# A change to a kernel

A Trainium2 kernel in raw Bass. Each change is traced through the code before it is run; then its result is given, and at the end why.

## The inputs

From the reference program:

~~~python
kernel_name = 'mk_decoder_preln_d1_seqx_r4_a85ea0'
~~~

The reference program's inputs, by name, type and shape:

~~~text
x: float32 [16, 128, 256]
ctx_1024: float32 [16, 128, 256]
L0_attn_Wq: float32 [256, 1024]
L0_attn_Wk: float32 [256, 1024]
L0_attn_Wv: float32 [256, 1024]
L0_attn_Wr: float32 [1024, 256]
L0_xattn_w_q: float32 [256, 1024]
L0_xattn_w_k: float32 [256, 1024]
L0_xattn_w_v: float32 [256, 1024]
L0_xattn_w_o: float32 [1024, 256]
L0_ffn_w_in: float32 [1024, 256]
L0_ffn_w_out: float32 [256, 512]
L0_ffn_w1: float32 [1024, 256]
L0_ffn_w2: float32 [8, 256, 512]
L0_ffn_wg: float32 [2, 256]
L0_ffn_we: float32 [8, 256]
L0_ffn_gb: float32 [2]
L0_ffn_eb: float32 [8]
~~~

## The kernel

This version passes the check below. Parts that the changes do not touch are left out, as marked.

~~~python
from contextlib import ExitStack
import concourse.bass as bass
from concourse import mybir
F32 = mybir.dt.float32
F32R = mybir.dt.float32r
BF16 = mybir.dt.bfloat16
ACT = mybir.ActivationFunctionType
ALU = mybir.AluOpType
AX = mybir.AxisListType
P = 128
B, S, D = 16, 128, 256
HEADS, HD = 16, 64
INNER = HEADS * HD
HID = 512
GROUPS, PER_GROUP = 2, 4
NE = GROUPS * PER_GROUP
NG = GROUPS + NE
TOP_K = 2
EPS = 1e-5
LARGE = 3e38
MASK = -50.0
SCALE = HD ** -0.5
TPG = 4
GT = TPG * P
NGRP = B // TPG
KT = D // P
PAIRS = HEADS // 2
HT = HID // P
HALF = HEADS // 2
CHUNK = KT * INNER
STAGES = 3
FIN = 2
OUTS = NE // 2 + 1
def build(nc, x, ctxT, wq, wk, wv, wr, xq, xk, xv, xr, w1, win, wout, w2, wgate, bgate, out):
    ctx = ExitStack()
    with ctx:
        def sem(name):
            return ctx.enter_context(nc.semaphore(name))
        def sb(name, shape, dt=F32, stack=ctx):
            return stack.enter_context(nc.sbuf_tensor(name, shape, dt))
        def ps(name):
            return ctx.enter_context(nc.psum_tensor(name, [P, 2, 512], F32))
        xres = sb("xres", [P, B, D])
        stage = sb("stage", [P, STAGES, CHUNK])
        ident = sb("ident", [P, P])
# ... lines 46 to 55 left out
        psS, psW, psT, psA = ps("psS"), ps("psW"), ps("psT"), ps("psA")
# ... lines 57 to 60 left out
        w_hi, w_lo, w_lo_pool = sem("w_hi"), sem("w_lo"), sem("w_lo_pool")
# ... lines 62 to 81 left out
        def flat(ap):
            return ap.rearrange("p a b -> p (a b)")
        def rows(g):
            return xres[:, bass.ds(g * TPG, TPG), :]
        def row_tile(g, t):
            return flat(xres[:, bass.ds(g * TPG + t, 1), :])
        def product(o, lhs, rhs, start, stop, **kw):
            (lh, ll), (rh, rl) = lhs, rhs
            nc.tensor.matmul(o, lh, rl, start=start, stop=False, **kw)
            nc.tensor.matmul(o, lh, rh, start=False, stop=False, **kw)
            return nc.tensor.matmul(o, ll, rh, start=False, stop=stop, **kw)
        def ln_stats(dve, g, row_g):
            for t in range(TPG):
                nc.vector.bn_stats(bnst[:, t, :], row_tile(row_g, t)).then_inc(bn_done, 1)
            dve.wait_ge(bn_done, (g + 1) * TPG)
            dve.sem_inc(bn_seen, 1)
            for t in range(TPG):
                nc.vector.bn_aggr(mv[:, t, :], bnst[:, t, :]).then_inc(mv_done, 1)
        def ln_rows(dve, g, row_g):
            dve.wait_ge(rstd_done, g + 1)
            if not (isinstance(g, int) and g == 0):
                dve.wait_ge(zT_mm, g * KT)
            for t in range(TPG):
                nc.vector.tensor_scalar(z[:, t, :], row_tile(row_g, t), mv[:, t, 0:1], rstd[:, t:t + 1],
                                        ALU.subtract, ALU.mult).then_inc(z_done, 1)
        def ln_scale(pool, g):
            pool.wait_ge(mv_done, (g + 1) * TPG)
            nc.gpsimd.tensor_tensor(veps[:], mv[:, :, 1], eps[:], ALU.add).then_inc(eps_done, 1)
            pool.wait_ge(eps_done, g + 1)
            nc.gpsimd.tensor_tensor(rstd[:], veps[:], mhalf[:], ALU.pow).then_inc(rstd_done, 1)
        def ln_rows_pool(pool, g, row_g, tiles):
            if 0 in tiles:
                pool.wait_ge(rstd_done, g + 1)
                pool.wait_ge(zT_mm, g * KT)
                pool.sem_inc(rstd_seen, 1)
            for t in tiles:
                nc.gpsimd.tensor_tensor(z[:, t, :], row_tile(row_g, t), mv[:, t, 0:1].broadcast_to([P, D]),
                                        ALU.subtract).then_inc(z_centred, 1)
            pool.wait_ge(z_centred, g * TPG + tiles[-1] + 1 - TPG)
            for t in tiles:
                nc.gpsimd.tensor_tensor(z[:, t, :], z[:, t, :], rstd[:, t:t + 1].broadcast_to([P, D]),
                                        ALU.mult).then_inc(z_done, 1)
        def z_transposes(pe, g, banks):
            pe.wait_ge(z_done, (g + 1) * TPG)
            for k in range(KT):
                for t in range(TPG):
                    mm = nc.tensor.transpose(banks[:, k, t * P:(t + 1) * P], z[:, t, k * P:(k + 1) * P], ident[:])
                mm.then_inc(zT_mm, 1)
        def z_split_hi(act, g, banks):
            for k in range(KT):
                act.wait_ge(zT_mm, g * KT + k + 1)
                nc.scalar.activation(zhi[:, k, :], banks[:, k, :], ACT.Copy).then_inc(z_hi, 1)
        def z_split_lo(dve, g, banks):
            for k in range(KT):
                dve.wait_ge(z_hi, g * KT + k + 1)
                nc.vector.tensor_tensor(zlo[:, k, :], banks[:, k, :], zhi[:, k, :].bitcast(F32),
                                        ALU.subtract).then_inc(z_lo, 1)
        def residual(dve, G, sub):
            dve.wait_ge(proj_mm, (G + 1) * PAIRS)
            for i in range(2):
                half = flat(xres[:, bass.ds((G - sub * NGRP) * TPG + 2 * i, 2), :])
                r = nc.vector.tensor_tensor(half, psA[:, i, :], half, ALU.add)
            r.then_inc(res_done, 1)
        L0 = 2 * NGRP
        MT = 2 * HT
        AB = [psS[:, 0, :], psS[:, 1, :], psW[:, 0, :], psW[:, 1, :]]
        def gate_logits(pe, g):
            pe.wait_ge(z_lo, (g + L0 + 1) * KT)
            for k in range(KT):
                mm = product(AB[2][0:NG, :], (gws[0][:, k, :], gws[1][:, k, :]), (zhi[:, k, :], zlo[:, k, :]),
                             k == 0, k == KT - 1)
            mm.then_inc(gate_mm, 1)
        def hidden_half(ws, m, half, k):
            c = slice(half * HID + (m % HT) * P, half * HID + (m % HT + 1) * P)
            return product(AB[2 * (m % 2) + half], (ws[0][:, k, c], ws[1][:, k, c]),
                           (zhi[:, k, :], zlo[:, k, :]), k == 0, k == KT - 1)
        w1s = [sb(f"w1_{n}", [P, KT, 2 * HID], F32R) for n in ("hi", "lo")]
        graw = sb("graw", [P, KT, NG])
        gbias = sb("gbias", [NG, 1])
        gws = [sb(f"gw_{n}", [P, KT, NG], F32R) for n in ("hi", "lo")]
        def piece(n, shape):
            return stage[:, n % STAGES, 0:shape[1] * shape[2]].rearrange("p (a b) -> p a b", a=shape[1])
        def load(sp, n, src):
            if n >= STAGES:
                sp.wait_ge(w_lo, n - STAGES + 1)
            sp.dma_start(piece(n, src.shape), src).then_inc(stage_in[n % STAGES], 16)
        def weights_hi(act, n, dst, scale=1.0):
            act.wait_ge(stage_in[n % STAGES], 16 * (n // STAGES + 1))
            nc.scalar.activation(dst, piece(n, dst.shape), ACT.Copy, scale=scale).then_inc(w_hi, 1)
        def weights_lo(dve, n, dst, hi, scale=1.0):
            dve.wait_ge(w_hi, n + 1)
            nc.vector.scalar_tensor_tensor(dst, piece(n, dst.shape), scale, hi.bitcast(F32),
                                           ALU.mult, ALU.subtract).then_inc(w_lo, 1)
        def k_rows(w):
            return w.rearrange("(k p) n -> p k n", p=P)
        w2_rows = w2.rearrange("(k p) (e n) -> k p e n", p=P, e=NE)
        att = ExitStack()
        with att:
            def ab(name, shape, dt=F32):
                return sb(name, shape, dt, att)
            wh = [ab(f"w{n}_hi", [P, KT, INNER], F32R) for n in "qkv"]
            wl = [ab(f"w{n}_lo", [P, KT, INNER], F32R) for n in "qkv"]
# ... lines 184 to 197 left out
            Q, K, V = 0, 1, 2
            HC, HP = INNER // 2, PAIRS // 2
            lower, upper = slice(0, HC), slice(HC, INNER)
            def columns(w, src, c, scale):
                return (k_rows(src)[:, :, c], wh[w][:, :, c], wl[w][:, :, c], scale)
            def pairs_(src, r):
                return (k_rows(src)[:, r, :], wo_hi[:, r, :], wo_lo[:, r, :], 1.0)
            pieces = [columns(Q, wq, lower, -SCALE), columns(K, wk, lower, 1.0), columns(V, wv, lower, 1.0),
                       columns(V, wv, upper, 1.0), columns(Q, wq, upper, -SCALE), columns(K, wk, upper, 1.0),
                       pairs_(wr, slice(0, PAIRS))]
            N_SELF = len(pieces)
            pieces += [columns(Q, xq, lower, -SCALE), columns(K, xk, lower, 1.0),
                       columns(V, xv, lower, 1.0), columns(V, xv, upper, 1.0), pairs_(xr, slice(0, HP)),
                       columns(Q, xq, upper, -SCALE), columns(K, xk, upper, 1.0), pairs_(xr, slice(HP, PAIRS))]
            N_ATT = len(pieces)
            pieces += [(k_rows(w1)[:, :, c], w1s[0][:, :, c], w1s[1][:, :, c], 1.0) for c in (lower, upper)]
            late_sources = [k_rows(win)] + [w2_rows[k] for k in range(HT)] + [k_rows(wout)]
            SWAPS = {(0, 0): (4, 5), (0, 1): (6,),
                     (NGRP - 1, 3): (7,), (NGRP - 1, 4): (8, 9), (NGRP - 1, 5): (10,), (NGRP - 1, 7): (11,),
                     (NGRP, 0): (12,), (NGRP, 1): (13, 14), (2 * NGRP - 1, 2): (15,), (2 * NGRP - 1, 3): (16,)}
            assert len(pieces) == 17
            STEPS = 2 * NGRP * PAIRS
            GATE_AT = (2 * NGRP - 1, 4)
            N_CONST = 6
            heads_ = [slice(h * HD, (h + 1) * HD) for h in range(2)]
            def banks(ps_):
                return flat(ps_[:]).rearrange("p (b h q) -> p b h q", b=TPG, h=2)
            def swaps(G, j):
                return SWAPS.get((G, j), ()) if isinstance(G, int) else ()
            block = att.enter_context(nc.Block())
            @block.sync
            def _(sp):
                xv_ = x.rearrange("(g t p) d -> g p t d", p=P, t=TPG)
                sp.dma_start(xres[:, 0:TPG, :], xv_[0]).then_inc(x_in[0], 16)
                for n in range(STAGES):
                    load(sp, n, pieces[n][0])
                ctx_v = ctxT.rearrange("(k p) t -> p k t", p=P)
                sp.dma_start(graw[:], k_rows(wgate)).then_inc(gate_in, 16)
                sp.dma_start(gbias[:], bgate).then_inc(gate_in, 16)
                for n in range(STAGES, N_SELF):
                    load(sp, n, pieces[n][0])
                for g in range(1, NGRP):
                    sp.dma_start(xres[:, g * TPG:(g + 1) * TPG, :], xv_[g]).then_inc(x_in[g], 16)
                sp.dma_start(craw, ctx_v[:, :, 0:GT]).then_inc(ctx_in, 16)
                for n in range(N_SELF, N_ATT):
                    load(sp, n, pieces[n][0])
                for g in range(1, NGRP):
                    sp.wait_ge(c_lo, g)
                    sp.dma_start(craw, ctx_v[:, :, g * GT:(g + 1) * GT]).then_inc(ctx_in, 16)
                sp.wait_ge(c_lo, NGRP)
                for n in range(N_ATT, len(pieces)):
                    load(sp, n, pieces[n][0])
                for i in range(STAGES):
                    load(sp, len(pieces) + i, late_sources[i])
            @block.gpsimd
            def _(pool):
                nc.gpsimd.memset(ident[:], 0.0).then_inc(zeroed, 1)
                nc.gpsimd.memset(mask[:], 0.0).then_inc(zeroed, 1)
                nc.gpsimd.memset(mhalf[:], -0.5).then_inc(consts, 1)
                nc.gpsimd.memset(eps[:], EPS).then_inc(consts, 1)
                for t in kd:
                    nc.gpsimd.memset(t[:].bitcast(F32), 0.0).then_inc(consts, 1)
                pool.wait_ge(zeroed, 2)
                nc.gpsimd.affine_select(out=ident[:], in_=ident[:], compare_op=ALU.not_equal, fill=1.0, base=0,
                                        pattern=[[-1, P]], channel_multiplier=1).then_inc(consts, 1)
                nc.gpsimd.affine_select(out=mask[:], in_=mask[:], compare_op=ALU.is_ge, fill=-MASK, base=0,
                                        pattern=[[-1, P]], channel_multiplier=1).then_inc(consts, 1)
                pool.wait_ge(consts, N_CONST)
                def step(G, j, after):
                    s = G * PAIRS + j
                    for i in range(2):
                        pool.wait_ge(recip_done, 2 * s + i + 1)
                        r = slice(i * TPG, (i + 1) * TPG)
                        nc.gpsimd.tensor_tensor(prob[:, r, :], prob[:, r, :],
                                                rsum[:, r].unsqueeze(2).broadcast_to([P, TPG, P]),
                                                ALU.mult).then_inc(prob_done, 1)
                        if (i, j) == (0, PAIRS - 2) and after == 1:
                            pool.wait_ge(c_hi, G + 2 - NGRP)
                            nc.gpsimd.tensor_tensor(flat(clo[:]), flat(craw), flat(chi[:]).bitcast(F32),
                                                    ALU.subtract).then_inc(c_lo, 1)
                    if j == 2:
                        ln_scale(pool, G + 1)
                    if j in (3, 4):
                        ln_rows_pool(pool, G + 1, G + 1 - after * NGRP, range((j - 3) * 2, (j - 3) * 2 + 2))
                ln_scale(pool, 0)
                with pool.Fori(0, NGRP - 1) as G:
                    for j in range(PAIRS):
                        step(G, j, 0)
                for j in range(PAIRS):
                    step(NGRP - 1, j, 1)
                with pool.Fori(NGRP, 2 * NGRP - 1) as G:
                    for j in range(PAIRS):
                        step(G, j, 1)
                for j in range(PAIRS):
                    step(2 * NGRP - 1, j, 2)
            @block.scalar
            def _(act):
                act.preload_act_table(ACT.Exp)
                def split_context(cg):
                    act.wait_ge(ctx_in, (cg + 1) * 16)
                    nc.scalar.activation(flat(chi[:]), flat(craw), ACT.Copy).then_inc(c_hi, 1)
                def qk_split(G, j):
                    n = G * PAIRS + j
                    act.wait_ge(qk_mm, 2 * n + 1)
                    nc.scalar.activation(q[0][:], psW[:, Q, :], ACT.Copy).then_inc(q_hi, 1)
                    act.wait_ge(qk_mm, 2 * n + 2)
                    for h, r in enumerate(heads_):
                        nc.scalar.activation(kd[0][r, :, h, :], psW[r, K, :].rearrange("p (b k) -> p b k", b=TPG),
                                             ACT.Copy).then_inc(k_hi, 1)
                def v_split(G, half, t, bank):
                    act.wait_ge(v_mm, G * 2 * TPG + half * TPG + t + 1)
                    nc.scalar.activation(v[0][:, t, half * HC:(half + 1) * HC], psW[:, bank, :], ACT.Copy).then_inc(v_hi, 1)
                def pT_split(s):
                    for i in range(2):
                        act.wait_ge(pT_mm, 2 * s + i - 1)
                        nc.scalar.activation(pT[0][:, i, :], psT[:, i, :], ACT.Copy).then_inc(pT_hi, 1)
                def oT_split(s, parity, i):
                    act.wait_ge(oT_mm, 2 * s + i - 1)
                    b = slice(2 * i, 2 * i + 2)
                    for h, r in enumerate(heads_):
                        nc.scalar.activation(oT[0][r, parity, b, :], banks(psT)[r, b, h, :], ACT.Copy).then_inc(oT_hi, 1)
                def step(G, j, after, first=False):
                    s = G * PAIRS + j
                    if not first:
                        pT_split(s)
                    for i in range(2):
                        act.wait_ge(min_done, 2 * s + i + 1)
                        if not first:
                            act.wait_ge(pT_mm, 2 * s + i - 1)
                        for n in range(i * TPG, (i + 1) * TPG):
                            e = nc.scalar.activation(prob[:, n, :], flat(psS[:])[:, n * P:(n + 1) * P], ACT.Exp,
                                                     bias=nmin[:, n:n + 1], scale=-1.0, accum_out=psum_[:, n:n + 1])
                        e.then_inc(exp_done, 1)
                        if i == 0 and (j + 1 < PAIRS or after < 2):
                            qk_split(G, j + 1)
                            if j == PAIRS - 2 and after == 1:
                                split_context(G + 1 - NGRP)
                        if not first:
                            oT_split(s, (j + 1) % 2, i)
                    if j < TPG:
                        v_split(G, 1, j, 0)
                    if j == PAIRS - 2:
                        z_split_hi(act, G + 1, psW)
                    if j == PAIRS - 1 and after < 2:
                        for t in range(TPG):
                            v_split(G + 1, 0, t, t % 2)
                    for n in swaps(G, j):
                        if n == N_ATT - 1:
                            act.wait_ge(proj_mm, NGRP * PAIRS)
                        _, hi, _, scale = pieces[n]
                        weights_hi(act, n, hi, scale)
                    if isinstance(G, int) and (G, j) == GATE_AT:
                        act.wait_ge(gate_in, 32)
                        nc.scalar.activation(gws[0][:], graw[:], ACT.Copy).then_inc(g_hi, 1)
                def first_hi(n):
                    weights_hi(act, n, pieces[n][1], pieces[n][3])
                first_hi(Q)
                z_split_hi(act, 0, psW)
# ... lines 356 to 384 left out
            def _(dve):
                def qk_split(G, j):
                    n = G * PAIRS + j
                    dve.wait_ge(q_hi, n + 1)
                    nc.vector.tensor_tensor(q[1][:], psW[:, Q, :], q[0][:].bitcast(F32), ALU.subtract).then_inc(q_lo, 1)
                    for h, r in enumerate(heads_):
                        dve.wait_ge(k_hi, 2 * n + h + 1)
                        nc.vector.tensor_tensor(kd[1][r, :, h, :], psW[r, K, :].rearrange("p (b k) -> p b k", b=TPG),
                                                kd[0][r, :, h, :].bitcast(F32), ALU.subtract).then_inc(k_lo, 1)
                def v_split(G, half, t, bank):
                    dve.wait_ge(v_hi, G * 2 * TPG + half * TPG + t + 1)
                    c = slice(half * HC, (half + 1) * HC)
                    nc.vector.tensor_tensor(v[1][:, t, c], psW[:, bank, :], v[0][:, t, c].bitcast(F32),
                                            ALU.subtract).then_inc(v_lo, 1)
                def pT_split(s):
                    for i in range(2):
                        dve.wait_ge(pT_hi, 2 * s + i - 1)
                        nc.vector.tensor_tensor(pT[1][:, i, :], psT[:, i, :], pT[0][:, i, :].bitcast(F32),
                                                ALU.subtract).then_inc(pT_lo, 1)
                def oT_split(s, parity, i):
                    b = slice(2 * i, 2 * i + 2)
                    for h, r in enumerate(heads_):
                        dve.wait_ge(oT_hi, 4 * s - 3 + 2 * i + h)
                        nc.vector.tensor_tensor(oT[1][r, parity, b, :], banks(psT)[r, b, h, :],
                                                oT[0][r, parity, b, :].bitcast(F32), ALU.subtract).then_inc(oT_lo, 1)
                def step(G, j, after, causal=True, first=False, sub=0):
                    s = G * PAIRS + j
                    row_g = G + 1 - after * NGRP
                    for i in range(2):
                        dve.wait_ge(s_mm, 2 * s + i + 1)
                        r = slice(i * TPG, (i + 1) * TPG)
                        if causal:
                            dve.sem_inc(s_seen, 1)
                            for n in range(TPG):
                                sc = psS[:, i, n * P:(n + 1) * P]
                                m = nc.vector.tensor_tensor_reduce(sc, sc, mask[:], 1.0, LARGE, ALU.add, ALU.min,
                                                                   nmin[:, i * TPG + n:i * TPG + n + 1])
                        else:
                            m = nc.vector.tensor_reduce(nmin[:, r], psS[:, i, :].rearrange("p (n k) -> p n k", k=P),
                                                        AX.X, ALU.min)
                        m.then_inc(min_done, 1)
                    if not first:
                        pT_split(s)
                    if j == 2:
                        if after:
                            dve.wait_ge(res_done, (G + 2 - NGRP if isinstance(G, int) else NGRP) + 1)
                        ln_stats(dve, G + 1, row_g)
                    for i in range(2):
                        dve.wait_ge(exp_done, 2 * s + i + 1)
                        r = slice(i * TPG, (i + 1) * TPG)
                        nc.vector.reciprocal(rsum[:, r], psum_[:, r]).then_inc(recip_done, 1)
                        if i == 0 and (j + 1 < PAIRS or after < 2):
                            qk_split(G, j + 1)
                        if not first:
                            oT_split(s, (j + 1) % 2, i)
                    if j == 1 and not (isinstance(G, int) and G == 0):
                        residual(dve, G - 1, sub)
                    if j < TPG:
                        v_split(G, 1, j, 0)
                    if j == PAIRS - 2:
                        z_split_lo(dve, G + 1, psW)
                    if j == PAIRS - 1 and after < 2:
                        for t in range(TPG):
                            v_split(G + 1, 0, t, t % 2)
                    for n in swaps(G, j):
                        _, hi, lo, scale = pieces[n]
                        weights_lo(dve, n, lo, hi, scale)
                    if isinstance(G, int) and (G, j) == GATE_AT:
                        dve.wait_ge(g_hi, 1)
                        nc.vector.tensor_tensor(gws[1][:], graw[:], gws[0][:].bitcast(F32),
                                                ALU.subtract).then_inc(g_lo, 1)
                def first_lo(n):
                    weights_lo(dve, n, pieces[n][2], pieces[n][1], pieces[n][3])
                dve.sem_inc(res_done, 1)
                dve.wait_ge(x_in[0], 16)
# ... lines 460 to 490 left out
                pT_split(STEPS)
                for i in range(2):
                    oT_split(STEPS, 1, i)
            @block.tensor
            def _(pe):
                pe.wait_ge(consts, N_CONST)
                def qk_project(sub, G, j):
                    jj = j % PAIRS
                    sources = [(zhi, zlo), (chi, clo) if sub == 1 else (zhi, zlo)]
                    if jj == 0:
                        g = G + j // PAIRS
                        pe.wait_ge(z_lo, (g + 1) * KT)
                    if jj % HP == 0:
                        pe.wait_ge(w_lo, (11 if jj == 0 else 14) if sub == 1 else (1 if jj == 0 else 6))
                    if j == 1:
                        pe.wait_ge(v_lo, G * 2 * TPG + TPG)
                    elif 2 <= j <= TPG + 1:
                        pe.wait_ge(v_lo, G * 2 * TPG + TPG + j - 1)
                    for n, (hi, lo) in enumerate(sources):
                        if n == K and jj == 0:
                            if sub == 1:
                                pe.wait_ge(c_lo, g + 1 - NGRP)
                            else:
                                pe.wait_ge(w_lo, 2)
                        for k in range(KT):
                            c = slice(jj * P, (jj + 1) * P)
                            mm = product(psW[:, n, :], (wh[n][:, k, c], wl[n][:, k, c]), (hi[:, k, :], lo[:, k, :]),
                                         k == 0, k == KT - 1)
                        mm.then_inc(qk_mm, 1)
                def v_project(sub, half, t, bank):
                    hi, lo = (chi, clo) if sub == 1 else (zhi, zlo)
                    c = slice(half * HALF * HD, (half + 1) * HALF * HD)
                    r = slice(t * P, (t + 1) * P)
                    for k in range(KT):
                        mm = product(psW[:, bank, :], (hi[:, k, r], lo[:, k, r]), (wh[V][:, k, c], wl[V][:, k, c]),
                                     k == 0, k == KT - 1)
                    mm.then_inc(v_mm, 1)
                def v_first_half(sub, G):
                    for t in range(TPG):
                        if t < 2:
                            pe.wait_ge((q_lo, k_lo)[t], (t + 1) * (G * PAIRS + 1))
                        else:
                            pe.wait_ge(v_lo, G * 2 * TPG + t - 1)
                        v_project(sub, 0, t, t % 2)
                def scores(s, first=False):
                    pe.wait_ge(q_lo, s + 1)
# ... lines 537 to 546 left out
                def p_transposes(s, first=False):
                    for i in range(2):
                        pe.wait_ge(prob_done, 2 * s + i - 1)
                        if not first:
                            pe.wait_ge(oT_lo, 4 * s - 6 + 2 * i)
                        for n in range(TPG):
                            mm = nc.tensor.transpose(psT[:, i, n * P:(n + 1) * P], prob[:, i * TPG + n, :], ident[:])
                        mm.then_inc(pT_mm, 1)
                def weighted_values(s, j):
                    c = slice(j * P, (j + 1) * P)
                    for i in range(2):
                        pe.wait_ge(pT_lo, 2 * s + i - 1)
                        for b in (2 * i, 2 * i + 1):
                            r = slice((b % 2) * D, (b % 2 + 1) * D)
                            mm = product(psT[:, i, r], tuple(t[:, b, c] for t in v), tuple(t[:, i, r] for t in pT),
                                         True, True, skip_group_check=True)
                        mm.then_inc(oT_mm, 1)
                def out_project(j, parity):
                    for t in range(TPG):
                        mm = product(psA[:, t // 2, (t % 2) * D:(t % 2 + 1) * D], tuple(o[:, parity, t, :] for o in oT),
                                     (wo_hi[:, j, :], wo_lo[:, j, :]), j == 0 and t % 2 == 0, j == PAIRS - 1,
                                     skip_group_check=True)
                    mm.then_inc(proj_mm, 1)
                def step(sub, G, j, after, depth=2):
                    s = G * PAIRS + j
                    scores(s, first=depth == 0)
                    if depth > 0:
                        p_transposes(s, first=depth == 1)
                    if j + 1 < PAIRS:
                        qk_project(sub, G, j + 1)
                    elif after < 2:
                        qk_project(after, G, j + 1)
                    else:
                        pe.wait_ge(gate_in, 32)
                        pe.wait_ge(g_lo, 1)
                        gate_logits(pe, 0)
                    if depth > 0:
                        if j == 1:
                            pe.wait_ge(v_lo, G * 2 * TPG + TPG)
                        if j == HP + 1:
                            pe.wait_ge(v_lo, G * 2 * TPG + 2 * TPG)
                        weighted_values(s, (j - 1) % PAIRS)
                    if depth > 1:
                        if j == 2:
                            pe.wait_ge(res_done, G + 1)
                            pe.wait_ge(w_lo, 12 if sub == 1 else N_SELF)
                        if j == HP + 2 and sub == 1:
                            pe.wait_ge(w_lo, N_ATT)
                        out_project((j - 2) % PAIRS, j % 2)
                    if j < TPG:
                        pe.wait_ge(q_lo, s + 2)
                        if j == 0:
                            pe.wait_ge(w_lo, 11 if sub == 1 else 4)
                        v_project(sub, 1, j, 0)
                    if j == PAIRS - 2:
                        pe.wait_ge(q_lo, s + 2)
                        pe.wait_ge(k_lo, 2 * (s + 2))
                        z_transposes(pe, G + 1, psW)
                    if j == PAIRS - 1 and after < 2:
                        v_first_half(after, G + 1)
                z_transposes(pe, 0, psW)
                qk_project(0, 0, 0)
                pe.wait_ge(w_lo, 3)
                v_first_half(0, 0)
                step(0, 0, 0, 0, depth=0)
                step(0, 0, 1, 0, depth=1)
                with pe.Fori(0, NGRP - 1) as G:
                    for j in range(2, PAIRS):
                        step(0, G, j, 0)
# ... lines 616 to 624 left out
                    for j in range(2):
                        step(1, G + 1, j, 1)
                for j in range(2, PAIRS):
                    step(1, 2 * NGRP - 1, j, 2)
                p_transposes(STEPS)
                out_project(PAIRS - 2, 0)
                pe.wait_ge(w_lo, len(pieces))
                pe.wait_ge(exp_done, 2 * STEPS)
                for k in range(KT):
                    hidden_half(w1s, 0, 0, k)
                weighted_values(STEPS, PAIRS - 1)
                for k in range(KT):
                    mm = hidden_half(w1s, 0, 1, k)
# ... lines 638 to 641 left out
        with ffn:
            def fb(name, shape, dt=F32):
                return sb(name, shape, dt, ffn)
            wouts = [fb(f"wout_{n}", [P, HT, D], F32R) for n in ("hi", "lo")]
# ... lines 646 to 666 left out
            OB = [psT[:, 0, :], psT[:, 1, :], psA[:, 0, :], psA[:, 1, :]]
            GSTEPS = 19
            N0 = len(pieces)
            parts = [(wins[0][:], wins[1][:])] + \
                    [tuple(w[:, k, :].rearrange("p (e n) -> p e n", e=NE) for w in w2s) for k in range(HT)] + \
                    [(wouts[0][:], wouts[1][:])]
            late = [(src, *hl) for src, hl in zip(late_sources, parts)]
            LATE_LO = [("pool", 1), ("pool", 2), ("dve", 1), ("pool", 3), ("dve", 2), ("dve", 3)]
            LATE_HI_AT = {1: (3,), 2: (4,), 3: (5,)}
            LATE_LO_AT = {0: (2,), 3: (4,), 4: (5,)}
            def wait_late(eng, i):
                who, n = LATE_LO[i]
                if who == "pool":
                    eng.wait_ge(w_lo_pool, n)
                else:
                    eng.wait_ge(w_lo, N0 + n)
            block2 = ffn.enter_context(nc.Block())
            @block2.sync
            def _(sp):
                for slot in stored:
                    sp.sem_inc(slot, 16)
                for i in range(STAGES, len(late)):
                    wait_late(sp, i - STAGES)
                    sp.dma_start(piece(N0 + i, late[i][0].shape), late[i][0]).then_inc(stage_in[(N0 + i) % STAGES], 16)
                with sp.Fori(0, NGRP) as g:
                    for t in range(TPG):
                        sp.wait_ge(fin_done, g * TPG + t + 1)
                        sp.dma_start(out[bass.ds((g * TPG + t) * P, P), :], fin[:, t % FIN, :]).then_inc(stored[t % FIN], 16)
                for slot in stored:
                    sp.wait_ge(slot, 16 * (B // FIN + 1))
            @block2.gpsimd
            def _(pool):
                nc.gpsimd.memset(earlier[:], 1.0).then_inc(ffn_ones, 1)
                pool.wait_ge(ffn_ones, 1)
                nc.gpsimd.affine_select(out=earlier[:], in_=earlier[:], compare_op=ALU.is_gt, fill=0.0, base=0,
                                        pattern=[[1, NE], [-1, NE]], channel_multiplier=0).then_inc(ffn_consts, 1)
                for i in [i for i, (who, _) in enumerate(LATE_LO) if who == "pool"]:
                    pool.wait_ge(w_hi, N0 + i + 1)
                    _, hi, lo = late[i]
                    nc.gpsimd.tensor_tensor(lo, piece(N0 + i, lo.shape), hi.bitcast(F32), ALU.subtract).then_inc(w_lo_pool, 1)
                with pool.Fori(2 * NGRP + 1, 3 * NGRP) as g:
                    ln_scale(pool, g)
            @block2.scalar
            def _(act):
                def group(g, first=False):
                    if not first:
                        z_split_hi(act, g + L0, psS)
                    for m in range(MT):
                        act.wait_ge(ab_mm, g * MT + m + 1)
                        if not (first and m < 2):
                            act.wait_ge(h_done, g * MT + m - 1)
                        nc.scalar.activation(silu[:, m % 2, :], AB[2 * (m % 2)], ACT.Silu).then_inc(silu_done, 1)
                        if m >= 1:
                            split(g, m - 1)
                        for i in LATE_HI_AT.get(m, ()) if first else ():
                            weights_hi(act, N0 + i, late[i][1])
                    split(g, MT - 1)
                    act.wait_ge(gate_step, g * GSTEPS + 4)
                    nc.scalar.activation(flat(probs[:]), flat(logits[:]), ACT.Exp).then_inc(gate_exp, 1)
                    act.preload_act_table(ACT.Silu)
                def split(g, m):
                    act.wait_ge(h_done, g * MT + m + 1)
                    nc.scalar.activation(hids[0][:, m, :], h[:, m % 2, :], ACT.Copy).then_inc(h_hi, 1)
                for i in range(STAGES):
                    weights_hi(act, N0 + i, late[i][1])
                group(0, first=True)
                with act.Fori(1, NGRP) as g:
                    group(g)
            @block2.vector
            def _(dve):
                def gating(g):
                    count = [0]
                    def link(ins):
                        count[0] += 1
                        ins.then_inc(gate_step, 1)
                    def linked():
                        dve.wait_ge(gate_step, g * GSTEPS + count[0])
                    def wide(ap, n):
                        return ap.unsqueeze(len(ap.shape)).broadcast_to([*ap.shape, n])
# ... lines 746 to 809 left out
                def split(g, m):
                    dve.wait_ge(h_hi, g * MT + m + 1)
                    nc.vector.tensor_tensor(hids[1][:, m, :], h[:, m % 2, :], hids[0][:, m, :].bitcast(F32),
                                            ALU.subtract).then_inc(h_lo, 1)
                def combine(g, t):
                    n0, a0 = g * TPG * OUTS + t * OUTS, (g * TPG + t + 1) * NE
# ... lines 816 to 836 left out
                    nc.vector.tensor_tensor(chains[0], chains[0], chains[1], ALU.add).then_inc(fin_done, 1)
                def outputs(g, more=True):
                    combine(g, 0)
                    if more:
                        ln_stats(dve, g + 1 + L0, g + 1)
                    combine(g, 1)
                    if more:
                        ln_rows(dve, g + 1 + L0, g + 1)
                    combine(g, 2)
                    if more:
                        z_split_lo(dve, g + 1 + L0, psS)
                    combine(g, 3)
# ... lines 849 to 858 left out
                outputs(NGRP - 1, more=False)
            @block2.tensor
            def _(pe):
                def hidden(g, first=False):
                    if not first:
                        gate_logits(pe, g)
                    for m in range(MT):
                        ws = w1s if m < HT else wins
                        if m == HT:
                            wait_late(pe, 0)
                        if m == 1:
                            pe.wait_ge(gate_copied, g + 1)
                        if m >= 2:
                            pe.wait_ge(h_done, g * MT + m - 1)
                        for half in range(2):
                            for k in range(KT):
                                if m == 0 and (half, k) == (1, 0):
                                    pe.wait_ge(gate_biased, g + 1)
                                if not (first and m == 0):
# ... lines 878 to 885 left out
                def outputs(g, more=True):
                    for t in range(TPG):
                        r = slice(t * P, (t + 1) * P)
                        for c in range(OUTS):
                            n = t * OUTS + c
                            shared = c == OUTS - 1
                            if t == 0:
                                if c == 0:
                                    wait_late(pe, 3)
                                    wait_late(pe, 4)
                                    pe.wait_ge(h_lo, g * MT + HT)
                                if shared:
                                    wait_late(pe, 5)
                                    pe.wait_ge(h_lo, g * MT + MT)
                            back, place = (n - 4) // OUTS, (n - 4) % OUTS
                            if place == OUTS - 1:
                                pe.wait_ge(out_used, g * TPG + back + 2)
                            else:
                                pe.wait_ge(acc_done, (g * TPG + back + 1) * NE + 2 * place + 2)
                            for k in range(HT):
                                m = HT + k if shared else k
                                lhs = (hids[0][:, m, r], hids[1][:, m, r])
                                cols_ = slice(c * 2 * D, (c + 1) * 2 * D)
# ... lines 909 to 921 left out
def kernel(**inputs):
# ... lines 923 to 926 left out
    def c(a):
        return _np.ascontiguousarray(a)
# ... lines 929 to 931 left out
    w2 = a["L0_ffn_w2"]
# ... lines 933 to 943 left out
    args = [nc.dram_tensor(n, v.shape, _mybir.dt.from_np(v.dtype), kind="ExternalInput").ap() for n, v in arrays.items()]
    out = nc.dram_tensor("out", (tokens, d), _mybir.dt.float32, kind="ExternalOutput").ap()
# ... lines 946 to 949 left out
~~~

## The check

Each version is built for the chip and then run in the instruction-level simulator with its race detector on. The run must end, and the outputs must be finite and agree with the reference within bounds. A version can fail by a data race, a semaphore race, a deadlock, NaN or inf, wrong values, a read of memory that it has not written, or a refusal by the build. The simulator fills memory that was never written with NaN and refuses most reads of bytes that still belong to an earlier tile.

## Change 1, to the kernel above

~~~diff
--- before.py
+++ after.py
@@ -18,6 +18,7 @@
 TOP_K = 2
 EPS = 1e-5
 LARGE = 3e38
+WARM = 16
 MASK = -50.0
 SCALE = HD ** -0.5
 TPG = 4
@@ -159,11 +160,26 @@
         graw = sb("graw", [P, KT, NG])
         gbias = sb("gbias", [NG, 1])
         gws = [sb(f"gw_{n}", [P, KT, NG], F32R) for n in ("hi", "lo")]
+        PIECES = [f"{w} {half}" for w, half in
+                  (("wq", "lower"), ("wk", "lower"), ("wv", "lower"), ("wv", "upper"), ("wq", "upper"), ("wk", "upper"),
+                   ("wr", "lower"), ("wr", "upper"),
+                   ("xq", "lower"), ("xk", "lower"), ("xv", "lower"), ("xv", "upper"), ("xr", "lower"), ("xq", "upper"),
+                   ("xk", "upper"), ("xr", "upper"), ("w1", "lower"), ("w1", "upper"))]
+        PIECES += ["win"] + [f"w2 {k}" for k in range(HT)] + ["wout"]
+        BY_POOL = ("wk upper", "wr lower", "wr upper", "xv lower", "xr lower", "xk upper", "xr upper",
+                   "w1 lower", "w1 upper", "win", "w2 0", "w2 2")
+        def wait_lo(eng, name):
+            before = PIECES[:PIECES.index(name) + 1]
+            by_pool = sum(n in BY_POOL for n in before)
+            if name in BY_POOL:
+                eng.wait_ge(w_lo_pool, by_pool)
+            else:
+                eng.wait_ge(w_lo, len(before) - by_pool)
         def piece(n, shape):
             return stage[:, n % STAGES, 0:shape[1] * shape[2]].rearrange("p (a b) -> p a b", a=shape[1])
         def load(sp, n, src):
             if n >= STAGES:
-                sp.wait_ge(w_lo, n - STAGES + 1)
+                wait_lo(sp, PIECES[n - STAGES])
             sp.dma_start(piece(n, src.shape), src).then_inc(stage_in[n % STAGES], 16)
         def weights_hi(act, n, dst, scale=1.0):
             act.wait_ge(stage_in[n % STAGES], 16 * (n // STAGES + 1))
@@ -172,6 +188,9 @@
             dve.wait_ge(w_hi, n + 1)
             nc.vector.scalar_tensor_tensor(dst, piece(n, dst.shape), scale, hi.bitcast(F32),
                                            ALU.mult, ALU.subtract).then_inc(w_lo, 1)
+        def weights_lo_pool(pool, n, dst, hi):
+            pool.wait_ge(w_hi, n + 1)
+            nc.gpsimd.tensor_tensor(dst, piece(n, dst.shape), hi.bitcast(F32), ALU.subtract).then_inc(w_lo_pool, 1)
         def k_rows(w):
             return w.rearrange("(k p) n -> p k n", p=P)
         w2_rows = w2.rearrange("(k p) (e n) -> k p e n", p=P, e=NE)
@@ -204,7 +223,7 @@
                 return (k_rows(src)[:, r, :], wo_hi[:, r, :], wo_lo[:, r, :], 1.0)
             pieces = [columns(Q, wq, lower, -SCALE), columns(K, wk, lower, 1.0), columns(V, wv, lower, 1.0),
                        columns(V, wv, upper, 1.0), columns(Q, wq, upper, -SCALE), columns(K, wk, upper, 1.0),
-                       pairs_(wr, slice(0, PAIRS))]
+                       pairs_(wr, slice(0, HP)), pairs_(wr, slice(HP, PAIRS))]
             N_SELF = len(pieces)
             pieces += [columns(Q, xq, lower, -SCALE), columns(K, xk, lower, 1.0),
                        columns(V, xv, lower, 1.0), columns(V, xv, upper, 1.0), pairs_(xr, slice(0, HP)),
@@ -212,10 +231,11 @@
             N_ATT = len(pieces)
             pieces += [(k_rows(w1)[:, :, c], w1s[0][:, :, c], w1s[1][:, :, c], 1.0) for c in (lower, upper)]
             late_sources = [k_rows(win)] + [w2_rows[k] for k in range(HT)] + [k_rows(wout)]
-            SWAPS = {(0, 0): (4, 5), (0, 1): (6,),
-                     (NGRP - 1, 3): (7,), (NGRP - 1, 4): (8, 9), (NGRP - 1, 5): (10,), (NGRP - 1, 7): (11,),
-                     (NGRP, 0): (12,), (NGRP, 1): (13, 14), (2 * NGRP - 1, 2): (15,), (2 * NGRP - 1, 3): (16,)}
-            assert len(pieces) == 17
+            SWAPS = {(0, 0): ("wq upper", "wk upper"), (0, 1): ("wr lower", "wr upper"),
+                     (NGRP - 1, 3): ("xq lower",), (NGRP - 1, 4): ("xk lower",), (NGRP - 1, 5): ("xv lower", "xv upper"),
+                     (NGRP - 1, 7): ("xr lower", "xq upper"), (NGRP, 0): ("xk upper",), (NGRP, 1): ("xr upper",),
+                     (2 * NGRP - 1, 1): ("w1 lower",), (2 * NGRP - 1, 5): ("w1 upper",)}
+            assert len(pieces) == PIECES.index("win")
             STEPS = 2 * NGRP * PAIRS
             GATE_AT = (2 * NGRP - 1, 4)
             N_CONST = 6
@@ -223,7 +243,7 @@
             def banks(ps_):
                 return flat(ps_[:]).rearrange("p (b h q) -> p b h q", b=TPG, h=2)
             def swaps(G, j):
-                return SWAPS.get((G, j), ()) if isinstance(G, int) else ()
+                return [(PIECES.index(n), n in BY_POOL) for n in SWAPS.get((G, j), ())] if isinstance(G, int) else []
             block = att.enter_context(nc.Block())
             @block.sync
             def _(sp):
@@ -279,16 +299,28 @@
                         ln_scale(pool, G + 1)
                     if j in (3, 4):
                         ln_rows_pool(pool, G + 1, G + 1 - after * NGRP, range((j - 3) * 2, (j - 3) * 2 + 2))
+                    for n, by_pool in swaps(G, j):
+                        _, hi, lo, _ = pieces[n]
+                        if by_pool:
+                            weights_lo_pool(pool, n, lo, hi)
                 ln_scale(pool, 0)
+                for j in range(2):
+                    step(0, j, 0)
                 with pool.Fori(0, NGRP - 1) as G:
-                    for j in range(PAIRS):
+                    for j in range(2, PAIRS):
                         step(G, j, 0)
-                for j in range(PAIRS):
+                    for j in range(2):
+                        step(G + 1, j, 0)
+                for j in range(2, PAIRS):
                     step(NGRP - 1, j, 1)
+                for j in range(2):
+                    step(NGRP, j, 1)
                 with pool.Fori(NGRP, 2 * NGRP - 1) as G:
-                    for j in range(PAIRS):
+                    for j in range(2, PAIRS):
                         step(G, j, 1)
-                for j in range(PAIRS):
+                    for j in range(2):
+                        step(G + 1, j, 1)
+                for j in range(2, PAIRS):
                     step(2 * NGRP - 1, j, 2)
             @block.scalar
             def _(act):
@@ -341,7 +373,7 @@
                     if j == PAIRS - 1 and after < 2:
                         for t in range(TPG):
                             v_split(G + 1, 0, t, t % 2)
-                    for n in swaps(G, j):
+                    for n, _ in swaps(G, j):
                         if n == N_ATT - 1:
                             act.wait_ge(proj_mm, NGRP * PAIRS)
                         _, hi, _, scale = pieces[n]
@@ -446,9 +478,10 @@
                     if j == PAIRS - 1 and after < 2:
                         for t in range(TPG):
                             v_split(G + 1, 0, t, t % 2)
-                    for n in swaps(G, j):
+                    for n, by_pool in swaps(G, j):
                         _, hi, lo, scale = pieces[n]
-                        weights_lo(dve, n, lo, hi, scale)
+                        if not by_pool:
+                            weights_lo(dve, n, lo, hi, scale)
                     if isinstance(G, int) and (G, j) == GATE_AT:
                         dve.wait_ge(g_hi, 1)
                         nc.vector.tensor_tensor(gws[1][:], graw[:], gws[0][:].bitcast(F32),
@@ -494,24 +527,26 @@
             @block.tensor
             def _(pe):
                 pe.wait_ge(consts, N_CONST)
+                for _ in range(WARM):
+                    nc.tensor.matmul(psA[:, 0, 0:P], ident[:], ident[:], start=True, stop=True)
                 def qk_project(sub, G, j):
                     jj = j % PAIRS
                     sources = [(zhi, zlo), (chi, clo) if sub == 1 else (zhi, zlo)]
                     if jj == 0:
                         g = G + j // PAIRS
                         pe.wait_ge(z_lo, (g + 1) * KT)
+                    half = "lower" if jj < HP else "upper"
                     if jj % HP == 0:
-                        pe.wait_ge(w_lo, (11 if jj == 0 else 14) if sub == 1 else (1 if jj == 0 else 6))
+                        wait_lo(pe, f"{'wx'[sub]}q {half}")
                     if j == 1:
                         pe.wait_ge(v_lo, G * 2 * TPG + TPG)
                     elif 2 <= j <= TPG + 1:
                         pe.wait_ge(v_lo, G * 2 * TPG + TPG + j - 1)
                     for n, (hi, lo) in enumerate(sources):
-                        if n == K and jj == 0:
-                            if sub == 1:
+                        if n == K and jj % HP == 0:
+                            wait_lo(pe, f"{'wx'[sub]}k {half}")
+                            if sub == 1 and jj == 0:
                                 pe.wait_ge(c_lo, g + 1 - NGRP)
-                            else:
-                                pe.wait_ge(w_lo, 2)
                         for k in range(KT):
                             c = slice(jj * P, (jj + 1) * P)
                             mm = product(psW[:, n, :], (wh[n][:, k, c], wl[n][:, k, c]), (hi[:, k, :], lo[:, k, :]),
@@ -526,6 +561,7 @@
                                      k == 0, k == KT - 1)
                     mm.then_inc(v_mm, 1)
                 def v_first_half(sub, G):
+                    wait_lo(pe, f"{'wx'[sub]}v lower")
                     for t in range(TPG):
                         if t < 2:
                             pe.wait_ge((q_lo, k_lo)[t], (t + 1) * (G * PAIRS + 1))
@@ -589,14 +625,14 @@
                     if depth > 1:
                         if j == 2:
                             pe.wait_ge(res_done, G + 1)
-                            pe.wait_ge(w_lo, 12 if sub == 1 else N_SELF)
-                        if j == HP + 2 and sub == 1:
-                            pe.wait_ge(w_lo, N_ATT)
+                            wait_lo(pe, f"{'wx'[sub]}r lower")
+                        if j == HP + 2:
+                            wait_lo(pe, f"{'wx'[sub]}r upper")
                         out_project((j - 2) % PAIRS, j % 2)
                     if j < TPG:
                         pe.wait_ge(q_lo, s + 2)
                         if j == 0:
-                            pe.wait_ge(w_lo, 11 if sub == 1 else 4)
+                            wait_lo(pe, f"{'wx'[sub]}v upper")
                         v_project(sub, 1, j, 0)
                     if j == PAIRS - 2:
                         pe.wait_ge(q_lo, s + 2)
@@ -606,7 +642,6 @@
                         v_first_half(after, G + 1)
                 z_transposes(pe, 0, psW)
                 qk_project(0, 0, 0)
-                pe.wait_ge(w_lo, 3)
                 v_first_half(0, 0)
                 step(0, 0, 0, 0, depth=0)
                 step(0, 0, 1, 0, depth=1)
@@ -628,7 +663,7 @@
                     step(1, 2 * NGRP - 1, j, 2)
                 p_transposes(STEPS)
                 out_project(PAIRS - 2, 0)
-                pe.wait_ge(w_lo, len(pieces))
+                wait_lo(pe, "w1 upper")
                 pe.wait_ge(exp_done, 2 * STEPS)
                 for k in range(KT):
                     hidden_half(w1s, 0, 0, k)
@@ -671,22 +706,17 @@
                     [tuple(w[:, k, :].rearrange("p (e n) -> p e n", e=NE) for w in w2s) for k in range(HT)] + \
                     [(wouts[0][:], wouts[1][:])]
             late = [(src, *hl) for src, hl in zip(late_sources, parts)]
-            LATE_LO = [("pool", 1), ("pool", 2), ("dve", 1), ("pool", 3), ("dve", 2), ("dve", 3)]
-            LATE_HI_AT = {1: (3,), 2: (4,), 3: (5,)}
-            LATE_LO_AT = {0: (2,), 3: (4,), 4: (5,)}
-            def wait_late(eng, i):
-                who, n = LATE_LO[i]
-                if who == "pool":
-                    eng.wait_ge(w_lo_pool, n)
-                else:
-                    eng.wait_ge(w_lo, N0 + n)
+            LATE_HI_AT = {0: (1,), 1: (2,), 2: (3,), 3: (4,), 5: (5,)}
+            LATE_LO_AT = {2: (2,), 4: (4,), 5: (5,)}
+            def late_name(i):
+                return PIECES[N0 + i]
             block2 = ffn.enter_context(nc.Block())
             @block2.sync
             def _(sp):
                 for slot in stored:
                     sp.sem_inc(slot, 16)
                 for i in range(STAGES, len(late)):
-                    wait_late(sp, i - STAGES)
+                    wait_lo(sp, late_name(i - STAGES))
                     sp.dma_start(piece(N0 + i, late[i][0].shape), late[i][0]).then_inc(stage_in[(N0 + i) % STAGES], 16)
                 with sp.Fori(0, NGRP) as g:
                     for t in range(TPG):
@@ -700,10 +730,9 @@
                 pool.wait_ge(ffn_ones, 1)
                 nc.gpsimd.affine_select(out=earlier[:], in_=earlier[:], compare_op=ALU.is_gt, fill=0.0, base=0,
                                         pattern=[[1, NE], [-1, NE]], channel_multiplier=0).then_inc(ffn_consts, 1)
-                for i in [i for i, (who, _) in enumerate(LATE_LO) if who == "pool"]:
-                    pool.wait_ge(w_hi, N0 + i + 1)
-                    _, hi, lo = late[i]
-                    nc.gpsimd.tensor_tensor(lo, piece(N0 + i, lo.shape), hi.bitcast(F32), ALU.subtract).then_inc(w_lo_pool, 1)
+                for i, (_, hi, lo) in enumerate(late):
+                    if late_name(i) in BY_POOL:
+                        weights_lo_pool(pool, N0 + i, lo, hi)
                 with pool.Fori(2 * NGRP + 1, 3 * NGRP) as g:
                     ln_scale(pool, g)
             @block2.scalar
@@ -727,8 +756,7 @@
                 def split(g, m):
                     act.wait_ge(h_done, g * MT + m + 1)
                     nc.scalar.activation(hids[0][:, m, :], h[:, m % 2, :], ACT.Copy).then_inc(h_hi, 1)
-                for i in range(STAGES):
-                    weights_hi(act, N0 + i, late[i][1])
+                weights_hi(act, N0, late[0][1])
                 group(0, first=True)
                 with act.Fori(1, NGRP) as g:
                     group(g)
@@ -865,7 +893,7 @@
                     for m in range(MT):
                         ws = w1s if m < HT else wins
                         if m == HT:
-                            wait_late(pe, 0)
+                            wait_lo(pe, "win")
                         if m == 1:
                             pe.wait_ge(gate_copied, g + 1)
                         if m >= 2:
@@ -891,11 +919,11 @@
                             shared = c == OUTS - 1
                             if t == 0:
                                 if c == 0:
-                                    wait_late(pe, 3)
-                                    wait_late(pe, 4)
+                                    wait_lo(pe, "w2 2")
+                                    wait_lo(pe, "w2 3")
                                     pe.wait_ge(h_lo, g * MT + HT)
                                 if shared:
-                                    wait_late(pe, 5)
+                                    wait_lo(pe, "wout")
                                     pe.wait_ge(h_lo, g * MT + MT)
                             back, place = (n - 4) // OUTS, (n - 4) % OUTS
                             if place == OUTS - 1:
~~~

### Trace

1. The hunks, in order (NGRP=4, PAIRS=8, HP=4, STAGES=3).
- `WARM = 16`: a new constant.
- `PIECES`, `BY_POOL`, `wait_lo`: names for 24 pieces; a wait on `w_lo` or `w_lo_pool`. `load` uses it for slot reuse of `stage`.
- `weights_lo_pool`: GpSimd reads `stage` and `hi`, writes `lo`; waits `w_hi`, increments `w_lo_pool`.
- `wr` becomes two pieces: N_SELF=8, N_ATT=16, `len(pieces)`=18.
- `SWAPS` renamed and moved; w1 pieces at (7,1) and (7,5). `swaps` returns (index, by_pool).
- Pool `step` gains the swaps; the pool loops are rotated by two steps.
- ACT unpacks the pair; DVE skips pool pieces.
- PE: 16 matmuls into `psA[:, 0, 0:P]`; `w_lo` waits become `wait_lo`; the tail waits on "w1 upper".
- Block 2: `LATE_HI_AT`, `LATE_LO_AT`, waits by name, one early `weights_hi`.

2. Counts. Indices: 0 wq lower, 1 wk lower, 2 wv lower, 3 wv upper, 4 wq upper, 5 wk upper, 6 wr lower, 7 wr upper, 8 xq lower, 9 xk lower, 10 xv lower, 11 xv upper, 12 xr lower, 13 xq upper, 14 xk upper, 15 xr upper, 16 w1 lower, 17 w1 upper, 18 win. `PIECES.index("win")`=18, so the assert holds. The `w_lo_pool` thresholds are wk upper 1, wr lower 2, wr upper 3, xv lower 4, xr lower 5, xk upper 6, xr upper 7, w1 lower 8, w1 upper 9, win 10. They are right only if the pool issues every one of these pieces.

3. Legality. `weights_lo_pool` has SBUF operands only, which GpSimd may use. It drops `scale`; the only pieces with `-SCALE` are the q pieces, and none is in `BY_POOL`. A `wr` half is 4×256=1024 elements, inside CHUNK=2048. `'wx'[sub]` gets 0 or 1, since `after` is passed only under `after < 2`.

4. Warm matmuls. They read `ident` after `pe.wait_ge(consts, N_CONST)`, which counts the `affine_select` on it. The next writer of `psA` bank 0 is `out_project`, also on PE, opening with `start` for `j == 0 and t % 2 == 0`. The Trainium skill, "PSUM — Partial Sum Buffer", states that matmuls start and complete in program order, so the later group overwrites. `residual` reads `psA` only after `proj_mm`.

5. Pool loop rotation. The steps run (0,0),(0,1); loop G=0..2 over j=2..7 then (G+1,0..1); (3,2..7); (4,0),(4,1); loop G=4..6 likewise; (7,2..7). All 64 steps appear once, in order. In the pool `after` matters only at j=2..6, where each G keeps its old value. `swaps` ends with `if isinstance(G, int) else []`, so it yields pieces only at (0,0..1), (3,2..7), (4,0..1) and (7,2..7).

6. First swaps: can the pool block what ACT needs? At (0,0) the pool has raised `prob_done` to 2, then waits `w_hi` ≥ 6. ACT writes pieces 4 and 5 at the end of its (0,0); loads 4 and 5 wait `w_lo` ≥ 2 and 3, from DVE alone. At (0,1) the pool waits `w_hi` ≥ 7 and 8; ACT's (0,1) needs PE step 1, whose `p_transposes` wait `prob_done` ≥ 1, 2, already given. Load 7 waits "wq upper", `w_lo` ≥ 5, from DVE at (0,0). PE at j=2 waits `w_lo_pool` ≥ 2 and gets it.

7. Middle swaps: are old weights overwritten under a reader? "xv upper" at (3,5): the last read is `v_project(0,1,3,0)` in PE (3,3), and ACT's `v_split(3,1,3,0)` waited on its `v_mm`. "xq upper" at (3,7): the last read is `qk_project(0,3,7)`, and ACT's `qk_split(3,7)` in (3,6) waited `qk_mm`. "xr lower" at (3,7): pair 3 is read in PE (3,5), ahead of the scores that ACT's `min_done` wait covers. "xr upper" is n=15=`N_ATT - 1`, so `act.wait_ge(proj_mm, NGRP * PAIRS)` still guards it. Each pool write of `lo` follows `pool.wait_ge(w_hi, n + 1)` and inherits these orders. Slot reuse: load n waits on the lo of n−3, which itself waited on the hi of n−3. After (4,1): `w_hi`=16, `w_lo_pool`=7.

8. The removed `pe.wait_ge(w_lo, 3)` returns as `wait_lo(pe, "wv lower")` in `v_first_half`, the same value 3. K upper now has its own wait at jj=4, needed because `w_lo` no longer covers it.

9. "w1 lower" sits at key `(2 * NGRP - 1, 1)` = (7,1). Is that step issued with an integer G? In the pool it comes from `with pool.Fori(NGRP, 2 * NGRP - 1) as G:` ... `for j in range(2): step(G + 1, j, 1)`, last trip G=6. There `G + 1` is a loop expression, `isinstance(G, int)` is false and `swaps` returns `[]`. The integer steps of group 7 are `for j in range(2, PAIRS): step(2 * NGRP - 1, j, 2)`; the passing key was (7,2). The piece is in `BY_POOL`, so DVE skips it too. No engine writes `w1s[1][:, :, lower]`, and `w_lo_pool` can reach at most 8 in the first block, through "w1 upper" at (7,5).

10. ACT's loop structure is left out (lines 356 to 384), so both cases are followed. Case one, ACT's (7,1) is also inside a loop: piece 16 gets no hi, and "w1 upper" at ACT's (7,5) brings `w_hi` to 17. The pool at (7,5) waits `w_hi` ≥ 18. ACT's next `w_hi` increment is in block 2. Before that, ACT's (7,7) waits `pT_mm` ≥ 2·63−1=125, from `p_transposes(63)`, which waits `prob_done` ≥ 125. That increment belongs to pool step (7,6), s=62, behind the blocked wait. The cycle is pool → ACT → PE → pool.

11. Case two, ACT issues (7,1) with an integer G: `w_hi` reaches 18, the pool writes "w1 upper", `w_lo_pool`=8. PE's tail `wait_lo(pe, "w1 upper")` needs 9, and so does load 20. The ninth increment is "win" in block 2, which waits `w_hi` ≥ 19 from `weights_hi(act, N0, ...)`. DVE's printed tail `oT_split(STEPS, 1, i)` waits `oT_hi`, which only ACT's first-block `oT_split` raises, after `oT_mm` from `weighted_values(STEPS, PAIRS - 1)`; that call stands after PE's blocked wait. ACT therefore cannot leave the first block, and PE never moves.

12. Does another fault come before the stall? `hidden_half(w1s, 0, 0, k)`, the first reader of the unwritten `w1s` bytes, is behind the wait for 9 and never issues. In case one SP stops at load 19 (`w_lo_pool` ≥ 8); load 18 refills slot 0 after "xr upper". In case two load 19 refills slot 1 after count 8, which followed `w_hi` ≥ 18 and so ACT's read of piece 16. Nothing unordered arises on the way.

13. Block 2, briefly. ACT's hi order is 18, then 19..23 at m=0,1,2,3,5, matching `w_hi`. PE's waits "w2 2" and "w2 3" cover the two producers. The use of `LATE_LO_AT` is left out. This block is not completed in either case.

14. Weighing. Steps 3 to 8 close on their waits. Step 9 loses one `w_lo_pool` increment on every schedule, and steps 10 and 11 both end in a wait cycle near step (7,5) or at PE's tail, ahead of any read of the unwritten weights. The forecast is a deadlock late in the attention block.

Verdict before the run: it deadlocks (chance of passing: 2 in 100).

### Result

The version deadlocked.

~~~text
DeadlockException: Deadlock detected!
simulate(): machine quiescent with 24 timeline(s) still parked — deadlock:
  core 0 I-102: parked on SemWait { wait: SyncWait { sync_type: semaphore, id: 115, ant_name: Some("w_lo_pool"), wait_mode: sem_ge_imm, wait_value: Some(8), wait_reg: None }, receive_overhead_ns: 0 }
  core 0 I-1810: parked on SemWait { wait: SyncWait { sync_type: semaphore, id: 145, ant_name: Some("pT_mm"), wait_mode: sem_ge_imm, wait_value: Some(125), wait_reg: None }, receive_overhead_ns: 8 }
  core 0 I-3466: parked on SemWait { wait: SyncWait { sync_type: semaphore, id: 146, ant_name: Some("pT_hi"), wait_mode: sem_ge_imm, wait_value: Some(125), wait_reg: None }, receive_overhead_ns: 7 }
[cut]
~~~

## Trying a fix

Step 9 found the fault and case one of step 10 is borne out: `w_lo_pool` ≥ 8 is load 19's wait, `pT_mm` ≥ 125 is ACT's at (7,7), and `pT_hi` ≥ 125 is DVE's behind it. The cut message omits the pool. "w1 lower" needs an integer step.

~~~diff
--- before.py
+++ after.py
@@ -235,5 +235,5 @@
                      (NGRP - 1, 3): ("xq lower",), (NGRP - 1, 4): ("xk lower",), (NGRP - 1, 5): ("xv lower", "xv upper"),
                      (NGRP - 1, 7): ("xr lower", "xq upper"), (NGRP, 0): ("xk upper",), (NGRP, 1): ("xr upper",),
-                     (2 * NGRP - 1, 1): ("w1 lower",), (2 * NGRP - 1, 5): ("w1 upper",)}
+                     (2 * NGRP - 1, 2): ("w1 lower",), (2 * NGRP - 1, 5): ("w1 upper",)}
             assert len(pieces) == PIECES.index("win")
             STEPS = 2 * NGRP * PAIRS
~~~

At (7,2) the pool has already raised `prob_done` to 118 and run `ln_scale` when it waits for `w_hi` ≥ 17; ACT's (7,2) needs only `prob_done` ≥ 116. Counts 8 and 9 then release loads 19 and 20 and PE's tail. The other keys name integer steps. The remaining risk is block 2, which the deadlock hid: its new order of late pieces traces without a cycle, but DVE's use of `LATE_LO_AT` is left out. Chance of passing: 88 in 100.

The patched version passed the check.

The pass confirms that "w1 lower" at (7,2) cures the fault: the piece is now written, and the counts that loads 19 and 20 and PE's tail await are reached. The patch gives up only the key one step earlier. That ACT issues (7,2) with an integer G was inferred, since its loops are left out; the pass bears it out. DVE skips this piece. Block 2 ran to its end; no run tested its hunks alone. The patched version was not run on a chip.

## Why change 1 failed

The deciding rule is in the code: `swaps` yields pieces only `if isinstance(G, int)`, so a one-off piece keyed to a step that an engine issues inside its `Fori` is dropped without an error.

The passing kernel had this piece at (7,2), which the changed pool issues as an integer step. The key protected it, and DVE made the `lo`.

A chip would hang too (not run): the awaited increments are never issued.

The trace in hindsight. Step 9 decided it. Step 10 rested on ACT's left-out loop structure and followed two cases; the message settles it for case one, and case two (step 11) did not occur. Step 7 leaned on the left-out `scores` for "xr lower", and step 13 left the use of `LATE_LO_AT` unseen. The patched version keeps those lines and passes, so the simulator finds no fault there; that settles nothing about the chip.

To carry over. When one-off work is keyed by (G, j) and picked up only under `isinstance(G, int)`, check, whenever a key or a loop is moved, that every engine that handles the piece issues that step outside its `Fori`. Then recount the semaphore thresholds from the increments really issued.
